# A change to a kernel

A Trainium2 kernel in raw Bass. Each change is traced through the code before it is run; then its result is given, and at the end why.

## The inputs

From the reference program:

~~~python
kernel_name = 'mk_adaln_d2_jaxref_r8_1da97c'
~~~

The reference program's inputs, by name, type and shape:

~~~text
L0_attn_x: float32 [8, 256, 128]
L0_attn_Wq: float32 [128, 128]
L0_attn_bq: float32 [128]
L0_attn_Wk: float32 [128, 128]
L0_attn_bk: float32 [128]
L0_attn_Wv: float32 [128, 128]
L0_attn_bv: float32 [128]
L0_attn_Wo: float32 [128, 128]
L0_attn_bo: float32 [128]
L0_ffn_router_w: float32 [16, 128]
L0_ffn_gate_up_proj: float32 [16, 128, 256]
L0_ffn_down_proj: float32 [16, 128, 128]
L0_ffn_shared_gate_w: float32 [512, 128]
L0_ffn_shared_up_w: float32 [512, 128]
L0_ffn_shared_down_w: float32 [128, 512]
L0_c: float32 [8, 128]
L0_wmod: float32 [128, 768]
L1_attn_W_Q: float32 [128, 128]
L1_attn_W_K: float32 [128, 128]
L1_attn_W_V: float32 [128, 128]
L1_attn_W_O: float32 [128, 128]
L1_ffn_w_gate: float32 [352, 128]
L1_ffn_w_up: float32 [352, 128]
L1_ffn_w_down: float32 [128, 352]
L1_c: float32 [8, 128]
L1_wmod: float32 [128, 768]
~~~

## The kernel

This version passes the check below. Parts that the changes do not touch are left out, as marked.

~~~python
from contextlib import ExitStack
import concourse.bass as bass
from concourse import mybir
ALU = mybir.AluOpType
ACT = mybir.ActivationFunctionType
AX_X = mybir.AxisListType.X
F32 = mybir.dt.float32
BF16 = mybir.dt.bfloat16
I32 = mybir.dt.int32
U32 = mybir.dt.uint32
ds = bass.ds
P = 128
NB, SEQ = 8, 256
TPB = SEQ // P
NT = NB * TPB
TOK = NB * SEQ
# ... lines 17 to 25 left out
BPT = P // BLK
# ... lines 27 to 29 left out
E, F = 16, 128
SF = 512
# ... lines 32 to 36 left out
W1 = 352
QB = 16
W1B = W1 // QB
LN_UNROLL = 8
ARENA = 25200
MAGIC = 1.5 * 2.0 ** 23
SA, CA, GA, SB, CB, GB = range(6)
def build(nc, x_in, ct_in, wmod_in, wattn0_in, bcol_in, brow_in, wattn1_in, router_in, wsh_in, wshd_in,
          wgu_in, wdn_in, ffn_up_in, ffn_down_in, out):
    with ExitStack() as ctx:
        def sb(name, shape, dt=F32):
            return ctx.enter_context(nc.sbuf_tensor(name, shape, dt))
        def sem(name):
            return ctx.enter_context(nc.semaphore(name))
        x = sb("x", [P, NT, P])
        hT = sb("hT", [P, TOK])
        h = sb("h", [P, NT, P])
        bc = sb("bc", [P, NB, 4, P])
        modc = sb("modc", [P, 2, 6, NB])
        modt = sb("modt", [P, 2, 2, NB])
        wattn = [sb(f"wattn{i}", [P, 4, P]) for i in range(2)]
        wmod = sb("wmod", [P, 2, 6, P])
# ... lines 59 to 62 left out
        ident = sb("ident", [P, P])
        identb = sb("identb", [P, P], BF16)
        stats = sb("stats", [P, NT, 6])
        lnt = sb("lnt", [P, 8, NT])
        xn = sb("xn", [P, 2, TPB, P])
        half = sb("half", [P, NT])
        weights = sb("weights", [P, 16 + 2 * SF + SF + E * 3 * F])
# ... lines 70 to 79 left out
            def take(self, n, dt=F32):
                words = n if dt in (F32, I32, U32) else (n + 1) // 2
                a = arena[:, self.at:self.at + words]
                self.at += words
                assert self.at <= ARENA, self.at
                return a if dt == F32 else a.bitcast(dt)
        ps = ctx.enter_context(nc.psum_tensor("ps", [P, 8, 512], F32))
        ps_nat = [ps[:, i, :] for i in (0, 1)]
        ps_t = [ps[:, 2:4, :].rearrange("p a n -> p (a n)"),
# ... lines 89 to 121 left out
        wu_nat = r.take(6 * P).rearrange("p (t k) -> p t k", t=6)
        wd_nat = r.take(W1)
        q_norm, q_magic = r.take(6 * P), r.take(6 * P)
        q_max, q_scale, q_inv = (r.take(6 * P // QB) for _ in range(3))
        expert = r.take(CAP, I32)
        assert r.at <= STACKS_AT
        r.at = STACKS_AT
# ... lines 129 to 146 left out
        r.at = STACKS_END
# ... lines 148 to 152 left out
        def sems(prefix, names="", **start):
            named = made.setdefault(prefix, {n: sem(f"{prefix}_{n}") for n in names.split()})
            return {**named, **{n + "0": start.get(n, 0) for n in named}}
# ... lines 156 to 160 left out
        mod = [sems(f"mod{i}", "col_mm col_read col_done bc_mm bc_read") for i in range(2)]
        LN_HALVES = NT // LN_UNROLL
        ln = [sems("ln", "stat fold root xn xn_free bank_free")]
        for i, xn_end in ((1, NT), (2, 2 * NT + LN_HALVES), (3, 3 * NT + LN_HALVES)):
            ln.append(sems("ln", stat=NT * i, fold=7 * i, root=i, xn=xn_end, xn_free=(NB + 2) * ((i + 1) // 2),
                            bank_free=(NB + 2) * ((i + 1) // 2)))
# ... lines 167 to 169 left out
        def pe_mod_columns(pe, L):
# ... lines 171 to 174 left out
            mm.then_inc(mod[L]["col_mm"], 1)
        def dve_mod_columns(dve, L):
            m = mod[L]
            dve.wait_ge(m["col_mm"], 1)
            dve.tensor_copy(modc[:, L].rearrange("p k b -> p (k b)"), ps_m[:, 0:6 * NB]).then_inc(m["col_read"], 1)
            dve.wait_ge(m["col_read"], 1)
            g, t1, t2 = modc[:, L, GA:GB + 1:3, :], modt[:, 0], modt[:, 1]
            scales = modc[:, L, CA:CB + 1:3, :]
            dve.tensor_scalar(scales, scales, 1.0, None, ALU.add).then_inc(m["col_done"], 1)
            dve.scalar_tensor_tensor(t1, g, -1.0, g, ALU.mult, ALU.max).then_inc(m["col_read"], 1)
            dve.tensor_scalar(t2, g, 0.0, 2.0, ALU.is_ge, ALU.mult).then_inc(m["col_read"], 1)
# ... lines 186 to 188 left out
            dve.scalar_tensor_tensor(g, t2, 1.0, t1, ALU.subtract, ALU.mult).then_inc(m["col_done"], 1)
        def pe_mod(pe, L):
            m = mod[L]
            pe.wait_ge(s_id, 4)
            pe.wait_ge(m["col_done"], 2)
            for b in range(NB):
                if b >= 2:
                    pe.wait_ge(m["bc_read"], b - 1)
                for n, kind in enumerate((GA, SB, CB)):
# ... lines 198 to 210 stand in the diff
            m = mod[L]
            for b in range(NB):
# ... lines 213 to 225 stand in the diff
                         x[:, ds(t, 1), :].rearrange("p a e -> p (a e)")).then_inc(s["stat"], 1)
        def dve_ln_stats(dve, s):
            with dve.Fori(0, NT // LN_UNROLL) as i:
                for j in range(LN_UNROLL):
                    dve_ln_tile_stats(dve, s, LN_UNROLL * i + j)
            dve_ln_fold(dve, s)
        def dve_ln_fold(dve, s):
            dve.wait_ge(s["stat"], s["stat0"] + NT)
            mean_e, var_e, mean_o, var_o = (stats[:, :, i] for i in (1, 2, 4, 5))
            mean2, mean, diff, varsum, sq, quarter, var = (lnt[:, i, :] for i in range(7))
            dve.tensor_tensor(mean2, mean_e, mean_o, ALU.add).then_inc(s["fold"], 1)
            dve.tensor_tensor(diff, mean_e, mean_o, ALU.subtract).then_inc(s["fold"], 1)
            dve.tensor_tensor(varsum, var_e, var_o, ALU.add).then_inc(s["fold"], 1)
            dve.wait_ge(s["fold"], s["fold0"] + 3)
            dve.tensor_scalar(mean, mean2, 0.5, None, ALU.mult).then_inc(s["fold"], 1)
            dve.tensor_tensor(sq, diff, diff, ALU.mult).then_inc(s["fold"], 1)
            dve.wait_ge(s["fold"], s["fold0"] + 5)
            dve.tensor_scalar(quarter, sq, 0.25, EPS, ALU.mult, ALU.add).then_inc(s["fold"], 1)
            dve.wait_ge(s["fold"], s["fold0"] + 6)
            dve.scalar_tensor_tensor(var, varsum, 1.0 / P, quarter, ALU.mult, ALU.add).then_inc(s["fold"], 1)
        def pool_ln_root(pool, s):
            pool.wait_ge(s_half, 1)
            pool.wait_ge(s["fold"], s["fold0"] + 7)
            pool.tensor_tensor(lnt[:, 7, :], lnt[:, 6, :], half[:], op=ALU.pow).then_inc(s["root"], 1)
        def dve_ln_apply(dve, s):
            dve.wait_ge(s["root"], s["root0"] + 1)
            with dve.Fori(0, NB // 4) as i:
                for c in range(4):
                    b, p = 4 * i + c, c % 2
                    dve.wait_ge(s["xn_free"], s["xn_free0"] + b + 1)
                    for k in range(TPB):
                        t = TPB * b + k
                        dve.tensor_scalar(xn[:, p, k, :], x[:, ds(t, 1), :].rearrange("p a e -> p (a e)"),
                                          lnt[:, 1, ds(t, 1)], lnt[:, 7, ds(t, 1)],
# ... lines 260 to 266 stand in the diff
                    b, p = 4 * i + c, c % 2
                    pe.wait_ge(s["xn"], s["xn0"] + TPB * b + TPB)
                    pe.wait_ge(s["bank_free"], s["bank_free0"] + b + 1)
                    for k in range(TPB):
                        tr = pe.transpose(ps_nat[p][:, k * P:(k + 1) * P], xn[:, p, k, :], ident[:])
                    tr.then_inc(s["xn_free"], 1)
        def act_ln_modulate(act, s, L):
            act.wait_ge(mod[L]["col_done"], 1)
            act.sem_inc(s["bank_free"], 2)
            with act.Fori(0, NB // 4) as i:
                for c in range(4):
                    b, p = 4 * i + c, c % 2
                    act.wait_ge(s["xn_free"], s["xn_free0"] + b + 3)
                    act.activation(hT[:, ds(b * SEQ, SEQ)], ps_nat[p][:, 0:SEQ], ACT.Identity,
                                   bias=modc[:, L, SA, ds(b, 1)],
                                   scale=modc[:, L, CA, ds(b, 1)]).then_inc(s["bank_free"], 1)
        def pe_project_qk(pe, s, L, k_src, i):
            if i == 0:
                pe.sem_inc(s["qk_free"], 4)
            for turn in range(2):
                c = 2 * i + turn
                pe.wait_ge(s["qk_free"], s["qk_free0"] + 4 * i + 2 * turn + 2)
                for side, src in ((0, hT), (1, k_src)):
                    pe.matmul(ps_t[turn][:, side * 512:side * 512 + 512], wattn[L][:, side, :],
                              src[:, ds(c * 512, 512)], start=True, stop=True).then_inc(s["qk_mm"], 1)
# ... lines 292 to 349 left out
        V_BANKS = [ps_nat[0], ps_nat[1], ps_pv, ps_m]
# ... lines 351 to 356 left out
        def dve_v_out(dve, s, L):
            for g in range(NT // 4):
                dve.wait_ge(s["v_mm"], s["v_mm0"] + g + 1)
                dst = v_nat[:, 4 * g:4 * g + 4, :]
                src = V_BANKS[g].rearrange("p (t e) -> p t e", t=4)
# ... lines 362 to 737 left out
        def sp_constants(sp, a):
            s = a.s
            sp.wait_ge(s["rows_zero"], s["rows_zero0"] + (5 if a.L == 0 else 9))
            for p in range(2):
# ... lines 742 to 744 left out
                if a.L == 1:
                    for n, st in enumerate((stack_k, stack_q)):
                        src = masks[0:BPT, n * 512:(n + 1) * 512].rearrange("p (g t) -> p g t", t=P)
# ... lines 748 to 794 left out
        moe = sems("moe", "zero zeroed weights consts h_ready hT_bank hT logit_mm router onehot count_mm "
# ... lines 796 to 800 left out
        def dve_ln_half(dve, s, ready, i):
            nb = LN_UNROLL // TPB
            for j in range(LN_UNROLL):
                t = LN_UNROLL * i + j
                dve.tensor_scalar(h[:, ds(t, 1), :].rearrange("p a e -> p (a e)"),
                                  x[:, ds(t, 1), :].rearrange("p a e -> p (a e)"),
                                  lnt[:, 1, ds(t, 1)], lnt[:, 7, ds(t, 1)], ALU.subtract, ALU.mult).then_inc(s["xn"], 1)
            hb = h[:, ds(LN_UNROLL * i, LN_UNROLL), :].rearrange("p (b t) e -> p b t e", b=nb)
            spread = lambda kind: bc[:, ds(nb * i, nb), kind, :].unsqueeze(2).to_broadcast([P, nb, TPB, P])
            dve.wait_ge(s["xn"], s["xn0"] + (LN_UNROLL + 1) * i + LN_UNROLL)
            dve.tensor_tensor(hb, hb, spread(2), ALU.mult).then_inc(s["xn"], 1)
            dve.wait_ge(s["xn"], s["xn0"] + (LN_UNROLL + 1) * i + LN_UNROLL + 1)
            dve.tensor_tensor(hb, hb, spread(1), ALU.add).then_inc(ready, 1)
# ... lines 814 to 876 left out
            dve.tensor_tensor(h_scaled, h[:], score.unsqueeze(2).to_broadcast([P, NT, P]), ALU.mult).then_inc(m["scaled"], 1)
        def dve_slots(dve):
            m = moe
            n = [6]
            def step(ins):
# ... lines 882 to 925 left out
            dve.tensor_tensor(by_batch(shared), by_batch(shared), gb, ALU.mult).then_inc(m["added"], 1)
            dve.wait_ge(m["added"], 1)
            dve.tensor_tensor(x[:], x[:], shared, ALU.add).then_inc(m["added"], 1)
# ... lines 929 to 932 left out
                dve.tensor_tensor(g, g, gb[:, i * NB // 2:(i + 1) * NB // 2], ALU.mult).then_inc(m["added"], 1)
                dve.wait_ge(m["added"], 2 * i + 3)
                dve.tensor_tensor(x[:, half_, :], x[:, half_, :], gathered[:, half_, :], ALU.add).then_inc(m["added"], 1)
            dve.wait_ge(m["added"], 6)
        def pe_shared(pe):
# ... lines 938 to 940 left out
            def down(c, f):
                pe.wait_ge(m["sh_act"], 4 * c + f + 1)
                if f == 0:
                    pe.wait_ge(m["sh_out"], c + 1)
                for k in range(4):
                    mm = pe.matmul(ps_pv[:, k * P:(k + 1) * P], shT[f][:, k * P:(k + 1) * P], w_shd[:, f, :],
                                   start=f == 0 and k == 0, stop=f == FT - 1, skip_group_check=True)
                mm.then_inc(m["down_mm"], 1)
# ... lines 949 to 999 left out
        class Item:
            def __init__(self, j, unroll, at):
                self.j, self.unroll, self.at = j, unroll, at
                self.i = unroll * j + at
            def buf(self, n):
                return self.at % n
            def turn(self, n):
                return self.unroll // n * self.j + self.at // n
            def reuses(self, n):
                return not isinstance(self.i, int) or self.i >= n
        def staged(eng, stages, items, unroll, head):
            depth = max(s[0] for s in stages)
            def step(j, c):
                for d, stage, *more in stages:
                    item = Item(j, unroll, c - d)
                    if not isinstance(item.i, int) or 0 <= item.i < items + sum(more):
                        stage(item)
            for j in range(head):
                for c in range(unroll):
                    step(j, c)
            with eng.Fori(head, items // unroll) as j:
                for c in range(unroll):
                    step(j, c)
            for i in range(items, items + depth):
                step(i // unroll, i % unroll)
# ... lines 1025 to 1043 left out
        def pe_experts(pe):
            m = moe
            def weights_of(w, t):
                _, es = nc.values_load_multi_w_load_instructions(
# ... lines 1048 to 1050 left out
            def t_in(t):
                p = t.buf(2)
                pe.wait_ge(m["slot_in"][t.buf(4)], 16 * (t.turn(4) + 1))
                if t.reuses(2):
                    pe.wait_ge(m["slot_T"], t.i - 1)
                for k in range(GT):
                    mm = pe.transpose(A_BANK[p][:, k, :], slot_in[t.buf(4)][:, k, :], ident[:])
                mm.then_inc(m["tA_mm"], 1)
            def gate_up(t):
                p = t.buf(2)
                w = weights_of(w_gu, t)
                pe.wait_ge(m["slot_T"], t.i + 1)
                if t.reuses(2):
                    pe.wait_ge(m["act"], t.i - 1)
                for k in range(GT):
                    mm = pe.matmul(G_BANK[p][:, k, :], slot_T[p][:, k, :], w[k], start=True, stop=True)
                mm.then_inc(m["gu_mm"], 1)
            def t_act(t):
                p = t.buf(2)
                pe.wait_ge(m["act"], t.i + 1)
                if t.reuses(2):
                    pe.wait_ge(m["ex_T"], t.i - 1)
                for k in range(GT):
                    mm = pe.transpose(B_BANK[p][:, k, :], ex_act[p][:, k, :], ident[:])
                mm.then_inc(m["tB_mm"], 1)
            def down(t):
                p = t.buf(2)
                w = weights_of(w_dn, t)
                pe.wait_ge(m["ex_T"], t.i + 1)
                if t.reuses(2):
                    pe.wait_ge(m["y"], t.i - 1)
                for k in range(GT):
                    mm = pe.matmul(Y_BANK[p][:, k, :], ex_T[p][:, k, :], w[k], start=True, stop=True)
                mm.then_inc(m["y_mm"], 1)
# ... lines 1085 to 1088 left out
        def act_experts(act):
            m = moe
            def silu(t):
                act.wait_ge(m["gu_mm"], t.i + 1)
                act.activation(ex_silu[t.buf(2)], G_BANK[t.buf(2)][:, :, 0:F], ACT.Silu).then_inc(m["silu"], 1)
# ... lines 1094 to 1099 left out
        def dve_experts(dve):
            m = moe
            def slot(t):
# ... lines 1103 to 1106 left out
            def gated(t):
                p = t.buf(2)
                dve.wait_ge(m["silu"], t.i + 1)
                if t.reuses(2):
                    dve.wait_ge(m["tB_mm"], t.i - 1)
                dve.tensor_tensor(ex_act[p], ex_silu[p], G_BANK[p][:, :, F:2 * F], ALU.mult).then_inc(m["act"], 1)
# ... lines 1113 to 1127 left out
        def pe_block_qk(pe):
            pe.wait_ge(sel["sum"], 1)
            pe.wait_ge(mod[1]["col_read"], 1)
            for side in range(2):
                mm = pe.matmul(ps_m[:, side * 64:side * 64 + 64], wattn[1][:, side, :], sums, start=True, stop=True)
# ... lines 1133 to 1138 left out
        def dve_select(dve):
# ... lines 1140 to 1150 left out
            blocks = lambda a: a.rearrange("p (b i n) -> p b i n", b=NB, i=NBLK)
            for i in range(NBLK):
                best = nc.values_load(best_at[i:i + 1, 0:1], engines=[mybir.EngineType.DVE], min_val=0, max_val=NBLK - 1,
                                      skip_runtime_bounds_check_because="the line above bounds it")
# ... lines 1155 to 1202 stand in the diff
            sp.dma_start(wu_nat[:, 5, :], ffn_up_in[2 * W1 - P:2 * W1, :]).then_inc(ffn["loaded"], 16)
            sp.dma_start(wd_nat, ffn_down_in).then_inc(ffn["loaded"], 16)
# ... lines 1205 to 1361 stand in the diff
                sp.dma_start(out[ds(t * PP, PP), :].rearrange("(t p) e -> p t e", p=P), x[:, ds(2 * t, 2), :]).then_inc(s_out, 16)
            sp.wait_ge(s_out, 16 * NPAIR)
        block = ctx.enter_context(nc.Block())
        @block.sync
        def _(sp):
            sp.dma_start(ct[:], ct_in).then_inc(s_in["ct"], 16)
            sp.dma_start(wmod[:, 0], wmod_in[:, 0]).then_inc(s_in["wmod"], 16)
            sp.dma_start(x[:], x_in.rearrange("(t p) e -> p t e", p=P)).then_inc(s_in["x"], 16)
            sp.dma_start(wattn[0][:], wattn0_in).then_inc(s_in["attn"], 16)
            sp.dma_start(bcol[:], bcol_in).then_inc(s_in["bias"], 16)
            sp.dma_start(brow[:], brow_in.unsqueeze(0).to_broadcast([P, 2, P])).then_inc(s_in["bias"], 16)
            for dst, src in ((w_router, router_in), (w_sh, wsh_in), (w_shd, wshd_in)):
                sp.dma_start(dst, src).then_inc(moe["weights"], 16)
# ... lines 1375 to 1378 left out
            sp.dma_start(wattn[1][:], wattn1_in).then_inc(s_in["attn"], 16)
# ... lines 1380 to 1385 left out
        def _(pool):
            pool.memset(half[:], -0.5).then_inc(s_half, 1)
            pool.memset(zeros[:], 0.0).then_inc(moe["zero"], 1)
            pool.memset(ident[:], 0.0).then_inc(s_id, 1)
            pool.memset(identb[:], 0.0).then_inc(s_id, 1)
            pool.wait_ge(s_id, 2)
            for m in (ident, identb):
                pool.affine_select(out=m[:], in_=m[:], compare_op=ALU.not_equal, fill=1.0, base=0,
                                   pattern=[[-1, P]], channel_multiplier=1).then_inc(s_id, 1)
            pool_ln_root(pool, ln[0])
            pool_constants(pool, att[0])
            pool_attention(pool, att[0])
            pool_ln_root(pool, ln[1])
# ... lines 1399 to 1404 left out
            pool_ln_root(pool, ln[2])
            pool_attention(pool, att[1])
            pool_ln_root(pool, ln[3])
            pool_ffn(pool)
        @block.scalar
# ... lines 1410 to 1416 stand in the diff
                act_split(act, att[0].s, 0, i)
# ... lines 1418 to 1426 stand in the diff
            act_attention(act, att[1])
            act_ffn(act)
        @block.vector
        def _(dve):
            dve_mod_columns(dve, 0)
            dve.wait_ge(s_in["x"], 16)
            dve_ln_stats(dve, ln[0])
            dve_ln_apply(dve, ln[0])
            dve_split(dve, att[0].s, 0)
            dve.wait_ge(s_in["bias"], 32)
# ... lines 1437 to 1439 left out
            dve_ln_fold(dve, ln[1])
            dve.wait_ge(ln[1]["root"], ln[1]["root0"] + 1)
            with dve.Fori(0, LN_HALVES) as i:
                dve_ln_half(dve, ln[1], moe["h_ready"], i)
# ... lines 1444 to 1448 left out
            dve_ln_stats(dve, ln[2])
            dve_ln_apply(dve, ln[2])
# ... lines 1451 to 1456 left out
            dve_ln_fold(dve, ln[3])
            dve_ffn(dve)
        @block.tensor
# ... lines 1460 to 1466 stand in the diff
            pe_project_qk(pe, att[0].s, 0, hT, 0)
            pe_project_v(pe, att[0].s, 0, hT)
            pe_project_qk(pe, att[0].s, 0, hT, 1)
            pe.wait_ge(att[0].s["v_read"], NT // 4)
            pe_attention(pe, att[0])
            pe_shared(pe)
# ... lines 1473 to 1481 stand in the diff
            pe.wait_ge(sel["copied"], NBLK)
            pe_project_qk(pe, att[1].s, 1, h_sel, 0)
            pe_project_v(pe, att[1].s, 1, h_sel)
            pe_project_qk(pe, att[1].s, 1, h_sel, 1)
            pe.wait_ge(att[1].s["v_read"], att[1].s["v_read0"] + NT // 4)
            pe_attention(pe, att[1])
            pe_ffn(pe)
def lay_out(inputs):
# ... lines 1490 to 1493 left out
    packed = {
        "x": a["L0_attn_x"].reshape(TOK, P),
        "ct": st(a["L0_c"].T, a["L1_c"].T),
        "wmod": st(a["L0_wmod"].reshape(P, 6, P), a["L1_wmod"].reshape(P, 6, P)),
# ... lines 1498 to 1522 left out
~~~

## The check

Each version is built for the chip and then run in the instruction-level simulator with its race detector on. The run must end, and the outputs must be finite and agree with the reference within bounds. A version can fail by a data race, a semaphore race, a deadlock, NaN or inf, wrong values, a read of memory that it has not written, or a refusal by the build. The simulator fills memory that was never written with NaN and refuses most reads of bytes that still belong to an earlier tile. The race detector takes semaphore waits and drains, with what follows from them, as order. Queue order serves between TensorE's matmuls and transposes, except in the row-tile case below; on another engine it does not order a compute instruction's write after an earlier compute instruction's read, whatever the distance. It also counts as data races, when nothing orders them, two engines on one PSUM bank and 32-partition quadrant, reads included; two matmuls from different row tiles of one tiling mode into one bank and quadrant; and two Pool instructions in which different Q7 cores both read or both write the same 16 partitions, the cores being counted from each operand's start partition. A wait on an engine's compute instruction covers its earlier compute instructions. Most reads of SBUF or PSUM bytes last written under another tensor's name are refused, padding included.

## Change 1, to the kernel above

~~~diff
--- before.py
+++ after.py
@@ -198,13 +198,14 @@
                     mm = pe.matmul(ps_nat[b % 2][:, n * P:(n + 1) * P], modc[:, L, kind, b:b + 1].to_broadcast([P, P]),
                                    ident[:], start=True, stop=True)
                 mm.then_inc(m["bc_mm"], 1)
-        def pe_mod_gb(pe, L):
+        def pe_mod_kind(pe, L, kind, done):
             m = mod[L]
             for g in range(2):
-                pe.wait_ge(m["bc_read"], NB - 1 + g)
+                if done:
+                    pe.wait_ge(m["bc_read"], done - 1 + g)
                 for b in range(4):
                     mm = pe.matmul(ps_nat[g][:, b * P:(b + 1) * P],
-                                   modc[:, L, GB, 4 * g + b:4 * g + b + 1].to_broadcast([P, P]), ident[:],
+                                   modc[:, L, kind, 4 * g + b:4 * g + b + 1].to_broadcast([P, P]), ident[:],
                                    start=True, stop=True)
                 mm.then_inc(m["bc_mm"], 1)
         def act_mod(act, L):
@@ -213,13 +214,11 @@
                 act.wait_ge(m["bc_mm"], b + 1)
                 act.activation(bc[:, b, 0:3, :], ps_nat[b % 2][:, 0:3 * P].rearrange("p (k e) -> p k e", k=3), ACT.Copy)\
                    .then_inc(m["bc_read"], 1)
-        def act_mod_gb(act, L):
+        def act_mod_kind(act, L, slot, done):
             m = mod[L]
-            if L:
-                act.wait_ge(moe["added"], 5)
             for g in range(2):
-                act.wait_ge(m["bc_mm"], NB + g + 1)
-                act.activation(bc[:, 4 * g:4 * g + 4, 3, :], ps_nat[g].rearrange("p (b e) -> p b e", b=4), ACT.Copy)\
+                act.wait_ge(m["bc_mm"], done + g + 1)
+                act.activation(bc[:, 4 * g:4 * g + 4, slot, :], ps_nat[g].rearrange("p (b e) -> p b e", b=4), ACT.Copy)\
                    .then_inc(m["bc_read"], 1)
         def dve_ln_tile_stats(dve, s, t):
             dve.bn_stats(stats[:, ds(t, 1), :].rearrange("p a s -> p (a s)"),
@@ -260,7 +259,7 @@
                                           ALU.subtract, ALU.mult).then_inc(s["xn"], 1)
         def pe_ln_transpose(pe, s, L):
             pe.wait_ge(s_id, 4)
-            pe.wait_ge(mod[L]["bc_read"], NB + 2)
+            pe.wait_ge(mod[L]["bc_read"], 2 if L else NB + 2)
             pe.sem_inc(s["xn_free"], 2)
             with pe.Fori(0, NB // 4) as i:
                 for c in range(4):
@@ -1155,48 +1154,53 @@
                 dve.tensor_copy(blocks(h_sel)[:, :, i, :],
                                 blocks(hT[:])[:, :, ds(best, 1), :].rearrange("p b i n -> p b (i n)"))\
                    .then_inc(sel["copied"], 1)
-        ffn = sems("ffn", "loaded q_step w_rounded h_rounded a_rounded wq wT_mm wT h_ready aq_step hq tA_mm xT gu_mm silu act aq tB_mm aT down y added")
+        ffn = sems("ffn", "loaded w_step wq wT_mm wT diag wd_mm wdT nmr xhat xT_mm hT h_mm max scale inv h_norm h_sq h_magic h_sum "
+                   "h_rounded hq qT_mm qT gu_mm silu act a_norm a_sq a_magic a_sum a_rounded aq aT_mm aT down added")
         s_out = sem("out_stored")
-        wuT = wmod[:, 0, :, :].rearrange("p k e -> p (k e)")[:, 0:2 * W1]
-        wdT = wattn[0][:, 0:3, :]
+        NPAIR = NT // 2
+        PP, PW = 2 * P, 2 * W1
+        wuT = wmod[:, 0, :, :].rearrange("p k e -> p (k e)")[:, 0:PW]
+        wdT = weights[:, 2048:2048 + NB * 3 * P].rearrange("p (b f e) -> p b f e", b=NB, f=3)
         r = Region()
-        PW, PP = 2 * W1, 2 * P
-        h_norm, h_magic, hq, xT = ([r.take(PP) for _ in range(2)] for _ in range(4))
-        h_max, h_scale, h_inv = ([r.take(PP // QB) for _ in range(2)] for _ in range(3))
-        f_silu, f_act, f_q, f_norm, f_magic = ([r.take(PW) for _ in range(2)] for _ in range(5))
-        f_max, f_scale, f_inv = ([r.take(PW // QB) for _ in range(2)] for _ in range(3))
+        wd_diag = [weights[:, 5120 + i * P:5120 + (i + 1) * P] for i in range(2)]
+        nmr = r.take(NT)
+        f_x, f_hT, h_sq, hq, xT = ([r.take(PP) for _ in range(2)] for _ in range(5))
+        h_magic = [r.take(PP, BF16) for _ in range(2)]
+        f_magic = [r.take(PW, BF16) for _ in range(2)]
+        h_norm, h_sum = ([r.take(PP) for _ in range(3)] for _ in range(2))
+        NBK = (PW + PP) // QB
+        f_max, f_scale, f_inv = ([r.take(NBK) for _ in range(4)] for _ in range(3))
+        f_silu, f_act, f_sq, f_q = ([r.take(PW) for _ in range(2)] for _ in range(4))
+        f_norm, f_sum = ([r.take(PW) for _ in range(2)] for _ in range(2))
         aT = [r.take(6 * P).rearrange("p (t f n) -> p t f n", t=2, f=3) for _ in range(2)]
-        f_y = [r.take(PP) for _ in range(2)]
-        Q_STEPS = 7
-        def fp4(eng, *operands):
-            blk = lambda a: a.rearrange("p (n k) -> p n k", k=QB)
-            C = 1.5 * 2.0 ** 22
-            wide = lambda a: a.unsqueeze(2).to_broadcast([P, a.shape[-1], QB])
-            for k in range(Q_STEPS):
-                for src, norm, magic, mx_, scale, inv, step, n0 in operands:
-                    if k:
-                        eng.wait_ge(step, n0 + k)
-                    if k == 0:
-                        ins = eng.tensor_reduce(mx_, blk(src), AX_X, ALU.max, apply_absolute_value=True)
-                    elif k == 1:
-                        ins = eng.tensor_scalar(scale, mx_, 1.0 / 6.0, 1e-12, ALU.mult, ALU.max)
-                    elif k == 2:
-                        ins = eng.reciprocal(inv, scale)
-                    elif k == 3:
-                        ins = eng.scalar_tensor_tensor(blk(norm), blk(src), 1.0 - 2.0 ** -21, wide(inv), ALU.mult, ALU.mult)
-                    elif k == 4:
-                        ins = eng.tensor_scalar(magic.bitcast(I32), norm.bitcast(I32), 0x7F800000, None, ALU.bitwise_and)
-                    elif k == 5:
-                        ins = eng.tensor_scalar(magic, magic, 1.0, C, ALU.max, ALU.mult)
-                    else:
-                        ins = eng.tensor_tensor(norm, norm, magic, ALU.add)
-                    ins.then_inc(step, 1)
-        def scaled(eng, out_, norm, magic, scale, rounded, n):
-            blk = lambda a: a.rearrange("p (n k) -> p n k", k=QB)
-            eng.tensor_tensor(norm, norm, magic, op=ALU.subtract).then_inc(rounded, 1)
-            eng.wait_ge(rounded, n)
-            n = norm.shape[-1] // QB
-            return eng.tensor_tensor(blk(out_), blk(norm), scale.unsqueeze(2).to_broadcast([P, n, QB]), op=ALU.mult)
+        Q_STEPS = 8
+        SHRINK = 1.0 - 2.0 ** -21
+        GROW = 2.0 ** 22 - 4.0
+        FLOOR = 1.5 * 2.0 ** 22
+        CURVE = (2.0 ** 23 / 12.0) ** 0.5
+        BASE = 2.0 ** 24 / 3.0
+        def blocks_of(a):
+            return a.rearrange("p (n k) -> p n k", k=QB)
+        def widen(a):
+            return a.unsqueeze(2).to_broadcast([P, a.shape[-1], QB])
+        def fp4(eng, src, norm, magic, mx_, scale, inv, step, n0):
+            eng.tensor_reduce(mx_, blocks_of(src), AX_X, ALU.max, apply_absolute_value=True).then_inc(step, 1)
+            eng.wait_ge(step, n0 + 1)
+            eng.tensor_scalar(scale, mx_, 1.0 / 6.0, 1e-12, ALU.mult, ALU.max).then_inc(step, 1)
+            eng.wait_ge(step, n0 + 2)
+            eng.reciprocal(inv, scale).then_inc(step, 1)
+            eng.wait_ge(step, n0 + 3)
+            eng.scalar_tensor_tensor(blocks_of(norm), blocks_of(src), SHRINK, widen(inv), ALU.mult, ALU.mult).then_inc(step, 1)
+            eng.wait_ge(step, n0 + 4)
+            eng.scalar_tensor_tensor(magic, norm, -1.0, norm, ALU.mult, ALU.max).then_inc(step, 1)
+            eng.wait_ge(step, n0 + 5)
+            eng.tensor_scalar(magic, magic, GROW, FLOOR, ALU.mult, ALU.max).then_inc(step, 1)
+            eng.wait_ge(step, n0 + 6)
+            eng.tensor_tensor(norm, norm, magic, ALU.add).then_inc(step, 1)
+            eng.wait_ge(step, n0 + 7)
+            eng.tensor_tensor(norm, norm, magic, ALU.subtract).then_inc(step, 1)
+            eng.wait_ge(step, n0 + 8)
+            return eng.tensor_tensor(blocks_of(src), blocks_of(norm), widen(scale), ALU.mult)
         def sp_ffn_weights(sp):
             sp.wait_ge(att[0].s["misc_read"], att[0].misc(NB - 1, "wo") + 1)
             sp.dma_start(wu_nat[:, 0:5, :], ffn_up_in[0:5 * P, :].rearrange("(t p) k -> p t k", p=P)).then_inc(ffn["loaded"], 16)
@@ -1205,157 +1209,275 @@
         def dve_ffn_weights(dve):
             f = ffn
             dve.wait_ge(f["loaded"], 48)
-            wu = wu_nat.rearrange("p t k -> p (t k)")
-            fp4(dve, (wu, q_norm, q_magic, q_max, q_scale, q_inv, f["q_step"], 0))
-            dve.wait_ge(f["q_step"], Q_STEPS)
-            scaled(dve, wu, q_norm, q_magic, q_scale, f["w_rounded"], 1).then_inc(f["wq"], 1)
+            fp4(dve, wu_nat.rearrange("p t k -> p (t k)"), q_norm, q_magic, q_max, q_scale, q_inv, f["w_step"], 0)\
+                .then_inc(f["wq"], 1)
             dve.wait_ge(f["wq"], 1)
-            qn, qm, qx, qs, qi = q_norm[:, 0:W1], q_magic[:, 0:W1], q_max[:, 0:W1B], q_scale[:, 0:W1B], q_inv[:, 0:W1B]
-            fp4(dve, (wd_nat, qn, qm, qx, qs, qi, f["q_step"], Q_STEPS))
-            dve.wait_ge(f["q_step"], 2 * Q_STEPS)
-            scaled(dve, wd_nat, qn, qm, qs, f["w_rounded"], 2).then_inc(f["wq"], 1)
+            fp4(dve, wd_nat, q_norm[:, 0:W1], q_magic[:, 0:W1], q_max[:, 0:W1B], q_scale[:, 0:W1B], q_inv[:, 0:W1B],
+                f["w_step"], Q_STEPS).then_inc(f["wq"], 1)
         def pe_ffn_weights(pe):
             f = ffn
             pe.wait_ge(f["wq"], 2)
             for t in range(6):
                 mm = pe.transpose(ps_t[0][:, t * P:(t + 1) * P], wu_nat[:, t, :], ident[:])
             mm.then_inc(f["wT_mm"], 1)
-            for t in range(3):
-                w = min(P, W1 - t * P)
-                mm = pe.transpose(ps_t[1][0:w, t * P:(t + 1) * P], wd_nat[:, t * P:t * P + w], ident[:])
-            mm.then_inc(f["wT_mm"], 1)
+            for b in range(NB):
+                pe.wait_ge(f["diag"], b + 1)
+                if b >= 2:
+                    pe.wait_ge(f["wdT"], 2 * b - 2)
+                for t in range(3):
+                    w = min(P, W1 - t * P)
+                    mm = pe.matmul(ps_t[1][0:w, (b % 2) * 512 + t * P:(b % 2) * 512 + (t + 1) * P],
+                                   wd_nat[:, t * P:t * P + w], wd_diag[b % 2], start=True, stop=True)
+                mm.then_inc(f["wd_mm"], 1)
         def act_ffn_weights(act):
             f = ffn
+            def diagonal(b):
+                if b >= 2:
+                    act.wait_ge(f["wd_mm"], b - 1)
+                act.activation(wd_diag[b % 2], ident[:], ACT.Copy, scale=modc[:, 1, GB, b:b + 1]).then_inc(f["diag"], 1)
             act.wait_ge(f["wT_mm"], 1)
             act.activation(wuT[:, 0:512], ps_t[0][:, 0:512], ACT.Copy).then_inc(f["wT"], 1)
             act.activation(wuT[:, 512:576], ps_t[0][:, 512:576], ACT.Copy).then_inc(f["wT"], 1)
             act.activation(wuT[:, 576:704], ps_t[0][:, 5 * P:6 * P], ACT.Copy).then_inc(f["wT"], 1)
-            act.wait_ge(f["wT_mm"], 2)
-            act.activation(wdT[:, 0:2, :], ps_t[1][:, 0:2 * P].rearrange("p (f e) -> p f e", f=2), ACT.Copy).then_inc(f["wT"], 1)
-            act.activation(wdT[0:W1 - 2 * P, 2, :], ps_t[1][0:W1 - 2 * P, 2 * P:3 * P], ACT.Copy).then_inc(f["wT"], 1)
-        NPAIR = NT // 2
-        FA, FY = ps[:, 0, 0:PP], ps[:, 1, 0:PP]
+            act.wait_ge(mod[1]["col_done"], 2)
+            diagonal(0)
+            diagonal(1)
+            for b in range(NB):
+                at = (b % 2) * 512
+                act.wait_ge(f["wd_mm"], b + 1)
+                act.activation(wdT[:, b, 0:2, :], ps_t[1][:, at:at + 2 * P].rearrange("p (f e) -> p f e", f=2), ACT.Copy)\
+                   .then_inc(f["wdT"], 1)
+                act.activation(wdT[0:W1 - 2 * P, b, 2, :], ps_t[1][0:W1 - 2 * P, at + 2 * P:at + 3 * P], ACT.Copy)\
+                   .then_inc(f["wdT"], 1)
+                if b + 2 < NB:
+                    diagonal(b + 2)
+        F_XT, F_QT = ps[:, 0, 0:PP], ps[:, 0, PP:2 * PP]
+        F_H = ps[:, 1, 0:PP]
         FGU = ps[:, 2:6, :].rearrange("p (t a) n -> p t a n", t=2)
         FB = ps[:, 6:8, :]
+        F_Y = FB[:, :, 3 * P:4 * P]
         def pairs(a):
             return a.rearrange("p (t n) -> p t n", t=2)
         def pe_ffn(pe):
             f = ffn
-            def t_in(t):
-                p = t.buf(2)
-                pe.wait_ge(f["hq"], t.i + 1)
-                pe.wait_ge(f["xT"], t.i)
+            def x_T(t):
+                pe.wait_ge(f["xhat"], 2 * t + 2)
+                if t:
+                    pe.wait_ge(f["hT"], t)
+                if t >= 3:
+                    pe.wait_ge(f["qT"], t - 2)
                 for n in range(2):
-                    mm = pe.transpose(FA[:, n * P:(n + 1) * P], hq[p][:, n * P:(n + 1) * P], ident[:])
-                mm.then_inc(f["tA_mm"], 1)
+                    mm = pe.transpose(F_XT[:, n * P:(n + 1) * P], f_x[t % 2][:, n * P:(n + 1) * P], ident[:])
+                mm.then_inc(f["xT_mm"], 1)
+            def h_back(t):
+                pe.wait_ge(f["hT"], t + 1)
+                if t:
+                    pe.wait_ge(f["h_norm"], t)
+                for n in range(2):
+                    mm = pe.transpose(F_H[:, n * P:(n + 1) * P], f_hT[t % 2][:, n * P:(n + 1) * P], ident[:])
+                mm.then_inc(f["h_mm"], 1)
+            def q_T(t):
+                pe.wait_ge(f["hq"], t + 1)
+                pe.wait_ge(f["hT"], min(t + 3, NPAIR))
+                if t:
+                    pe.wait_ge(f["qT"], t)
+                for n in range(2):
+                    mm = pe.transpose(F_QT[:, n * P:(n + 1) * P], hq[t % 2][:, n * P:(n + 1) * P], ident[:])
+                mm.then_inc(f["qT_mm"], 1)
             def gate_up(t):
-                p = t.buf(2)
-                pe.wait_ge(f["xT"], t.i + 1)
-                pe.wait_ge(f["act"], t.i)
+                pe.wait_ge(f["qT"], t + 1)
+                if t:
+                    pe.wait_ge(f["act"], t)
                 for n in range(2):
                     for a in range(2):
-                        mm = pe.matmul(FGU[:, n, a, 0:W1], xT[p][:, n * P:(n + 1) * P], wuT[:, a * W1:(a + 1) * W1],
+                        mm = pe.matmul(FGU[:, n, a, 0:W1], xT[t % 2][:, n * P:(n + 1) * P], wuT[:, a * W1:(a + 1) * W1],
                                        start=True, stop=True)
                 mm.then_inc(f["gu_mm"], 1)
-            def t_act(t):
-                pe.wait_ge(f["aq"], t.i + 1)
-                pe.wait_ge(f["aT"], 2 * t.i)
+            def a_T(t):
+                pe.wait_ge(f["aq"], t + 1)
+                if t:
+                    pe.wait_ge(f["added"], t)
                 for n in range(2):
                     for c in range(3):
                         w = min(P, W1 - c * P)
                         mm = pe.transpose(FB[0:w, n, c * P:(c + 1) * P],
-                                          f_q[t.buf(2)][:, n * W1 + c * P:n * W1 + c * P + w], ident[:])
-                mm.then_inc(f["tB_mm"], 1)
+                                          f_q[t % 2][:, n * W1 + c * P:n * W1 + c * P + w], ident[:])
+                mm.then_inc(f["aT_mm"], 1)
             def down(t):
-                pe.wait_ge(f["aT"], 2 * t.i + 2)
-                pe.wait_ge(f["y"], t.i)
+                pe.wait_ge(f["aT"], 2 * t + 2)
                 for n in range(2):
                     for c in range(3):
                         w = min(P, W1 - c * P)
-                        mm = pe.matmul(FY[:, n * P:(n + 1) * P], aT[t.buf(2)][0:w, n, c, :], wdT[0:w, c, :],
+                        mm = pe.matmul(F_Y[:, n, :], aT[t % 2][0:w, n, c, :], wdT[0:w, t, c, :],
                                        start=c == 0, stop=c == 2)
                 mm.then_inc(f["down"], 1)
-            pe.wait_ge(f["wT"], 5)
-            staged(pe, [(0, t_in), (0, gate_up), (2, t_act), (2, down)], NPAIR, 2, 2)
+            pe.wait_ge(f["wT"], 3)
+            pe.wait_ge(f["wdT"], 2 * NB)
+            x_T(0)
+            h_back(0)
+            for s in range(NPAIR + 4):
+                if s + 1 < NPAIR:
+                    x_T(s + 1)
+                if 0 <= s - 1 < NPAIR:
+                    q_T(s - 1)
+                    gate_up(s - 1)
+                if s + 1 < NPAIR:
+                    h_back(s + 1)
+                if 0 <= s - 3 < NPAIR:
+                    a_T(s - 3)
+                    down(s - 3)
         def act_ffn(act):
             f = ffn
-            def x_T(t):
-                act.wait_ge(f["tA_mm"], t.i + 1)
-                if t.reuses(2):
-                    act.wait_ge(f["gu_mm"], t.i - 1)
-                act.activation(xT[t.buf(2)], FA, ACT.Copy).then_inc(f["xT"], 1)
+            def normal(t):
+                for n in range(2):
+                    if t >= 2 and n == 0:
+                        act.wait_ge(f["xT_mm"], t - 1)
+                    act.activation(f_x[t % 2][:, n * P:(n + 1) * P], x[:, 2 * t + n, :], ACT.Identity,
+                                   bias=nmr[:, 2 * t + n:2 * t + n + 1], scale=lnt[:, 7, 2 * t + n:2 * t + n + 1])\
+                       .then_inc(f["xhat"], 1)
+            def modulate(t):
+                act.wait_ge(f["xT_mm"], t + 1)
+                if t >= 2:
+                    act.wait_ge(f["h_mm"], t - 1)
+                act.activation(f_hT[t % 2], F_XT, ACT.Identity, bias=modc[:, 1, SB, t:t + 1], scale=modc[:, 1, CB, t:t + 1])\
+                   .then_inc(f["hT"], 1)
+            def h_magic_(t):
+                act.wait_ge(f["h_norm"], t + 1)
+                if t >= 2:
+                    act.wait_ge(f["hq"], t - 1)
+                act.activation(h_sq[t % 2], h_norm[t % 3], ACT.Square, scale=CURVE).then_inc(f["h_sq"], 1)
+                act.wait_ge(f["h_sq"], t + 1)
+                act.activation(h_magic[t % 2], h_sq[t % 2], ACT.Copy, bias=BASE).then_inc(f["h_magic"], 1)
+            def q_T(t):
+                act.wait_ge(f["qT_mm"], t + 1)
+                if t >= 2:
+                    act.wait_ge(f["gu_mm"], t - 1)
+                act.activation(xT[t % 2], F_QT, ACT.Copy).then_inc(f["qT"], 1)
             def silu(t):
-                act.wait_ge(f["gu_mm"], t.i + 1)
-                if t.reuses(2):
-                    act.wait_ge(f["act"], t.i - 1)
-                act.activation(pairs(f_silu[t.buf(2)]), FGU[:, :, 0, 0:W1], ACT.Silu).then_inc(f["silu"], 1)
+                act.wait_ge(f["gu_mm"], t + 1)
+                if t >= 2:
+                    act.wait_ge(f["act"], t - 1)
+                act.activation(pairs(f_silu[t % 2]), FGU[:, :, 0, 0:W1], ACT.Silu).then_inc(f["silu"], 1)
+            def a_magic(t):
+                act.wait_ge(f["a_norm"], t + 1)
+                if t >= 2:
+                    act.wait_ge(f["aq"], t - 1)
+                act.activation(f_sq[t % 2], f_norm[t % 2], ACT.Square, scale=CURVE).then_inc(f["a_sq"], 1)
+                act.wait_ge(f["a_sq"], t + 1)
+                act.activation(f_magic[t % 2], f_sq[t % 2], ACT.Copy, bias=BASE).then_inc(f["a_magic"], 1)
             def a_T(t):
-                act.wait_ge(f["tB_mm"], t.i + 1)
-                if t.reuses(2):
-                    act.wait_ge(f["down"], t.i - 1)
-                act.activation(aT[t.buf(2)][:, :, 0:2, :], FB[:, :, 0:2 * P].rearrange("p t (f n) -> p t f n", f=2),
+                act.wait_ge(f["aT_mm"], t + 1)
+                if t >= 2:
+                    act.wait_ge(f["down"], t - 1)
+                act.activation(aT[t % 2][:, :, 0:2, :], FB[:, :, 0:2 * P].rearrange("p t (f n) -> p t f n", f=2),
                                ACT.Copy).then_inc(f["aT"], 1)
                 rest_ = W1 - 2 * P
-                act.activation(aT[t.buf(2)][0:rest_, :, 2, :], FB[0:rest_, :, 2 * P:3 * P], ACT.Copy).then_inc(f["aT"], 1)
-            staged(act, [(0, x_T), (0, silu), (2, a_T)], NPAIR, 2, 2)
+                act.activation(aT[t % 2][0:rest_, :, 2, :], FB[0:rest_, :, 2 * P:3 * P], ACT.Copy).then_inc(f["aT"], 1)
+            act.wait_ge(f["nmr"], 1)
+            normal(0)
+            normal(1)
+            modulate(0)
+            for s in range(NPAIR + 4):
+                if s + 1 < NPAIR:
+                    modulate(s + 1)
+                if s + 2 < NPAIR:
+                    normal(s + 2)
+                if 0 <= s - 1 < NPAIR:
+                    q_T(s - 1)
+                if s < NPAIR:
+                    h_magic_(s)
+                if 0 <= s - 2 < NPAIR:
+                    a_magic(s - 2)
+                if 0 <= s - 1 < NPAIR:
+                    silu(s - 1)
+                if 0 <= s - 3 < NPAIR:
+                    a_T(s - 3)
+        AB, HB = slice(0, PW // QB), slice(PW // QB, NBK)
         def dve_ffn(dve):
             f = ffn
-            def quantise(t):
-                a = Item(t.j, t.unroll, t.at - 2)
-                with_h = not isinstance(t.i, int) or t.i < NPAIR
-                with_a = not isinstance(a.i, int) or a.i >= 0
-                operands = []
+            def add(t):
+                dve.wait_ge(f["down"], t + 1)
+                xt = x[:, 2 * t:2 * t + 2, :]
+                dve.tensor_tensor(xt, F_Y, xt, ALU.add).then_inc(f["added"], 1)
+            dve.wait_ge(ln[3]["root"], ln[3]["root0"] + 1)
+            dve.scalar_tensor_tensor(nmr, lnt[:, 1, :], -1.0, lnt[:, 7, :], ALU.mult, ALU.mult).then_inc(f["nmr"], 1)
+            for s in range(NPAIR + 4):
+                h, a, q = s, s - 2, s % 4
+                with_h, with_a = h < NPAIR, 0 <= a < NPAIR
+                n = (1 if with_h else 0) + (1 if with_a else 0)
+                if n:
+                    cols = slice(0 if with_a else PW // QB, NBK if with_h else PW // QB)
+                    if with_h:
+                        dve.wait_ge(f["h_mm"], h + 1)
+                        if s >= 4:
+                            dve.wait_ge(f["hq"], s - 3)
+                        dve.tensor_reduce(f_max[q][:, HB], blocks_of(F_H), AX_X, ALU.max, apply_absolute_value=True)\
+                           .then_inc(f["max"], 1)
+                    if with_a:
+                        dve.wait_ge(f["silu"], a + 1)
+                        if a >= 2:
+                            dve.wait_ge(f["a_norm"], a - 1)
+                        dve.tensor_tensor(pairs(f_act[a % 2]), pairs(f_silu[a % 2]), FGU[:, :, 1, 0:W1], ALU.mult)\
+                           .then_inc(f["act"], 1)
+                        dve.wait_ge(f["act"], a + 1)
+                        if s >= 6:
+                            dve.wait_ge(f["aq"], a - 3)
+                        dve.tensor_reduce(f_max[q][:, AB], blocks_of(f_act[a % 2]), AX_X, ALU.max,
+                                          apply_absolute_value=True).then_inc(f["max"], 1)
+                    done = min(s + 1, NPAIR) + max(0, min(s - 1, NPAIR))
+                    dve.wait_ge(f["max"], done)
+                    dve.tensor_scalar(f_scale[q][:, cols], f_max[q][:, cols], 1.0 / 6.0, 1e-12, ALU.mult, ALU.max)\
+                       .then_inc(f["scale"], 1)
+                    dve.wait_ge(f["scale"], s + 1)
+                    dve.reciprocal(f_inv[q][:, cols], f_scale[q][:, cols]).then_inc(f["inv"], 1)
+                    dve.wait_ge(f["inv"], s + 1)
+                    if with_h:
+                        dve.scalar_tensor_tensor(blocks_of(h_norm[h % 3]), blocks_of(F_H), SHRINK, widen(f_inv[q][:, HB]),
+                                                 ALU.mult, ALU.mult).then_inc(f["h_norm"], 1)
+                    if with_a:
+                        if a >= 2:
+                            dve.wait_ge(f["a_sum"], a - 1)
+                        dve.scalar_tensor_tensor(blocks_of(f_norm[a % 2]), blocks_of(f_act[a % 2]), SHRINK,
+                                                 widen(f_inv[q][:, AB]), ALU.mult, ALU.mult).then_inc(f["a_norm"], 1)
+                if 0 <= s - 4 < NPAIR:
+                    add(s - 4)
+                if with_h:
+                    dve.wait_ge(f["h_magic"], h + 1)
+                    if h >= 3:
+                        dve.wait_ge(f["hq"], h - 2)
+                    dve.tensor_tensor(h_sum[h % 3], h_magic[h % 2], h_norm[h % 3], ALU.subtract)\
+                       .then_inc(f["h_sum"], 1)
                 if with_a:
-                    p = a.buf(2)
-                    dve.wait_ge(f["silu"], a.i + 1)
-                    dve.tensor_tensor(pairs(f_act[p]), pairs(f_silu[p]), FGU[:, :, 1, 0:W1], ALU.mult).then_inc(f["act"], 1)
-                    if a.reuses(2):
-                        dve.wait_ge(f["aq"], a.i - 1)
-                    dve.wait_ge(f["act"], a.i + 1)
-                    operands.append((f_act[p], f_norm[p], f_magic[p], f_max[p], f_scale[p], f_inv[p],
-                                     f["aq_step"], Q_STEPS * a.i))
-                if with_h:
-                    p = t.buf(2)
-                    if t.reuses(2):
-                        dve.wait_ge(f["hq"], t.i - 1)
-                    operands.append((h[:].rearrange("p t e -> p (t e)")[:, ds(t.i * PP, PP)], h_norm[p], h_magic[p],
-                                     h_max[p], h_scale[p], h_inv[p], f["q_step"], Q_STEPS * t.i + 2 * Q_STEPS))
-                fp4(dve, *operands)
-            def gated(t):
-                dve.wait_ge(f["down"], t.i + 1)
-                if t.reuses(2):
-                    dve.wait_ge(f["added"], t.i - 1)
-                dve.tensor_tensor(pairs(f_y[t.buf(2)]), pairs(FY), bc[:, ds(t.i, 1), 3, :].to_broadcast([P, 2, P]),
-                                  ALU.mult).then_inc(f["y"], 1)
-            def quantise_next(t):
-                if not isinstance(t.i, int) or t.i > 0:
-                    quantise(t)
-            dve.wait_ge(ln[3]["root"], ln[3]["root0"] + 1)
-            for i in range(LN_HALVES):
-                dve_ln_half(dve, ln[3], f["h_ready"], i)
-                dve.wait_ge(f["h_ready"], i + 1)
-                if i == 0:
-                    quantise(Item(0, 2, 0))
-            staged(dve, [(0, quantise_next, 2), (4, gated)], NPAIR, 2, 3)
+                    dve.wait_ge(f["a_magic"], a + 1)
+                    if a >= 2:
+                        dve.wait_ge(f["aq"], a - 1)
+                    dve.tensor_tensor(f_sum[a % 2], f_magic[a % 2], f_norm[a % 2], ALU.subtract)\
+                       .then_inc(f["a_sum"], 1)
         def pool_ffn(pool):
             f = ffn
             def h_out(t):
-                p = t.buf(2)
-                pool.wait_ge(f["q_step"], Q_STEPS * t.i + 3 * Q_STEPS)
-                if t.reuses(2):
-                    pool.wait_ge(f["tA_mm"], t.i - 1)
-                scaled(pool, hq[p], h_norm[p], h_magic[p], h_scale[p], f["h_rounded"], t.i + 1).then_inc(f["hq"], 1)
+                pool.wait_ge(f["h_sum"], t + 1)
+                pool.tensor_tensor(h_sum[t % 3], h_magic[t % 2], h_sum[t % 3], op=ALU.subtract)\
+                    .then_inc(f["h_rounded"], 1)
+                pool.wait_ge(f["h_rounded"], t + 1)
+                if t >= 2:
+                    pool.wait_ge(f["qT_mm"], t - 1)
+                pool.tensor_tensor(blocks_of(hq[t % 2]), blocks_of(h_sum[t % 3]), widen(f_scale[t % 4][:, HB]), op=ALU.mult)\
+                    .then_inc(f["hq"], 1)
             def a_out(t):
-                p = t.buf(2)
-                pool.wait_ge(f["aq_step"], Q_STEPS * t.i + Q_STEPS)
-                if t.reuses(2):
-                    pool.wait_ge(f["tB_mm"], t.i - 1)
-                scaled(pool, f_q[p], f_norm[p], f_magic[p], f_scale[p], f["a_rounded"], t.i + 1).then_inc(f["aq"], 1)
-            def add(t):
-                pool.wait_ge(f["y"], t.i + 1)
-                xt = x[:, ds(2 * t.i, 2), :]
-                pool.tensor_tensor(xt, xt, pairs(f_y[t.buf(2)]), op=ALU.add).then_inc(f["added"], 1)
-            staged(pool, [(0, h_out), (2, a_out), (4, add)], NPAIR, 2, 3)
+                pool.wait_ge(f["a_sum"], t + 1)
+                pool.tensor_tensor(f_sum[t % 2], f_magic[t % 2], f_sum[t % 2], op=ALU.subtract)\
+                    .then_inc(f["a_rounded"], 1)
+                pool.wait_ge(f["a_rounded"], t + 1)
+                if t >= 2:
+                    pool.wait_ge(f["aT_mm"], t - 1)
+                pool.tensor_tensor(blocks_of(f_q[t % 2]), blocks_of(f_sum[t % 2]), widen(f_scale[(t + 2) % 4][:, AB]), op=ALU.mult)\
+                    .then_inc(f["aq"], 1)
+            for s in range(NPAIR + 2):
+                if s < NPAIR:
+                    h_out(s)
+                if s >= 2:
+                    a_out(s - 2)
         def sp_out(sp):
             with sp.Fori(0, NPAIR) as t:
                 sp.wait_ge(ffn["added"], t + 1)
@@ -1410,7 +1532,7 @@
         def _(act):
             act_mod_silu(act)
             act_mod(act, 0)
-            act_mod_gb(act, 0)
+            act_mod_kind(act, 0, 3, NB)
             act_ln_modulate(act, ln[0], 0)
             act.wait_ge(s_in["bias"], 32)
             for i in range(2):
@@ -1418,9 +1540,8 @@
             act_attention(act, att[0])
             act_shared(act)
             act_experts(act)
-            act_mod(act, 1)
+            act_mod_kind(act, 1, 0, 0)
             act_ffn_weights(act)
-            act_mod_gb(act, 1)
             act_ln_modulate(act, ln[2], 1)
             for i in range(2):
                 act_split(act, att[1].s, 1, i)
@@ -1460,7 +1581,7 @@
         def _(pe):
             pe_mod_columns(pe, 0)
             pe_mod(pe, 0)
-            pe_mod_gb(pe, 0)
+            pe_mod_kind(pe, 0, GB, NB)
             pe_ln_transpose(pe, ln[0], 0)
             pe.wait_ge(s_in["attn"], 16)
             pe.wait_ge(ln[0]["bank_free"], NB + 2)
@@ -1473,9 +1594,9 @@
             pe_experts(pe)
             pe.wait_ge(moe["y"], NGROUP)
             pe_mod_columns(pe, 1)
-            pe_mod(pe, 1)
+            pe.wait_ge(mod[1]["col_done"], 2)
+            pe_mod_kind(pe, 1, GA, 0)
             pe_ffn_weights(pe)
-            pe_mod_gb(pe, 1)
             pe_ln_transpose(pe, ln[2], 1)
             pe.wait_ge(s_in["attn"], 32)
             pe_block_qk(pe)
~~~

### Trace

1. Hunks in order.
 - `pe_mod_kind`/`act_mod_kind` generalise the GB pass: ps_nat[0..1], `bc` slot, `bc_mm`, `bc_read`. The `added` 5 wait is removed.
 - `pe_ln_transpose` waits for `bc_read` 2 on layer 1.
 - New `ffn` semaphores and arena takes; `wdT` moves to `weights` 2048:5120 and `wd_diag` to 5120:5376.
 - `fp4` is rewritten. The weight path builds eight gated copies of the down weights (banks 4, 5).
 - The FFN pipeline is rewritten on PE, ACT, DVE and Pool, banks 0 to 7.
 - Callers follow, with layer 1 only computing GA.

2. Layer 1 modulation. PE waits for `col_done` 2, writes both ps_nat banks, and increments `bc_mm` to 1 and 2. ACT waits for 1 and 2 and writes `bc` slot 0. `pe_ln_transpose` waits for `bc_read` 2, so both banks have been read. Does dropping `added` 5 expose slot 3? Layer 1 no longer writes slot 3; the FFN takes SB, CB and GB from `modc`. Slots 1 and 2 of layer 0 also stay intact. Any other reader waiting on `bc_read` would be in left-out lines.

3. Space. In words: 16 + 10·256 + 256 + 704 + 6·256 + 12·60 + 8·704 + 4·704 + 1536 = 15776, under 25200. `weights` holds 16+1024+512+6144 = 7696 columns and the new views end at 5376. They overlap expert weights. ACT writes them only after `wT_mm` 1, which PE raises after its expert matmuls. The tensor name stays `weights`.

4. `fp4` counts. Eight increments run from max to the final subtract, matching `Q_STEPS = 8`; the second call starts at 8. Each read-after-write on DVE has its wait, and `wq` 1 separates the calls. Rounding uses |n|·(2^22−4) floored at 1.5·2^22. n=1.75 gives 7340025 with ulp 0.5, n=2.5 gives 10485750 with ulp 1, n=5 gives 20971500 with ulp 2: steps 0.5, 1, 2, as FP4 needs. Ties there land on 2, 2 and 4, and SHRINK keeps most values off ties. Just above 2, magic 2^23−8 still yields 2.

5. Activation magic in BF16: is it too coarse? BASE + n²·2^23/12 gives 5592405 at 0, 2^23 at 2, 2^24 at 4, about 30.8M at 6. BF16 spacing below 2^23 is 32768, so only |n| from about 1.994 to 2.012 snaps to 2^23, where either ulp rounds to 2. Near 4 the snap is about 3.994 to 4.012, also yielding 4. `magic - norm` is fp32, and `magic - sum` returns the rounded norm with its sign. BF16 values have even fp32 mantissas, so ties agree too.

6. Gated weights. `wd_nat` as stationary and diag(g) as moving give wd[e,w]·g[e] with w on partitions. For b≥2, PE waits for `wdT` 2b−2, meaning both copies of b−2. `diagonal(b)` waits for `wd_mm` b−1, meaning matmul b−2. At b=7: `diag` 8, `wdT` 12. Even and odd b use banks 4 and 5. Earlier bank 5 readers lie behind `moe["y"]` NGROUP. NPAIR = NB = 8 and a pair is one batch, so `wdT[..., t, ...]` matches. Who later reuses `wd_nat`'s arena bytes stands in left-out lines, so that cannot be settled here.

7. Bank 0 holds both F_XT and F_QT. Can PE write one while ACT reads the other? At step s, `x_T(s+1)` waits for `hT` s+1 and, from t=3, `qT` t−2 = s−1, covering the last q_T(s−2). Then `q_T(s-1)` waits for `hT` s+2, so modulate(s+1) has read. At s=8, min gives 8. No overlap remains.

8. Other banks. F_H: `h_back(t)` waits for `h_norm` t. FGU: ACT reads banks 2 and 4, then DVE reads 3 and 5; `gate_up(t)` waits for `act` t, which follows `silu`. Banks 6, 7: `a_T(t)` waits for `added` t; `down` waits for `aT` 2t+2; DVE adds after `down`. Accumulation is sequential per bank, no other start falls inside, and `F_Y` columns 384:512 miss the transposes. The add has one PSUM input.

9. DVE counts. s=0: `max` 1; s=2: formula 3+1=4, increments 1+1+2=4; s=9: 8+8=16. `scale` and `inv` reach s+1 each step through 9. f_scale slot reuse: HB waits for `hq` s−3, AB for `aq` a−3 from s=6.

10. Does `h_norm[h % 3]` get overwritten before h_sum(h−3) has read it? No wait for `h_sum` itself precedes that write. At step h−1 DVE waited for `h_magic` h; ACT's item h−1 had waited for `hq` h−2; Pool's item h−3 had waited for `h_sum` h−2. That chain covers the read. ACT's Square of h−3 is covered by `h_magic` as well.

11. Remaining buffers. `f_norm` waits for `a_sum` a−1; `f_act` for `a_norm` a−1; `h_sum` for `hq` h−2; `f_sum` for `aq` a−1. `h_magic`/`h_sq` wait for `hq` t−1, the `f_` pair for `aq` t−1. `hq`, `f_q`, `xT`, `aT`, `f_x`, `f_hT` wait for the t−2 consumer. ACT's reads of `lnt` and `x` follow `nmr`, behind DVE's root wait. The add into x follows `down`, hence `xhat`.

12. Hang? At step s, PE x_T(s+1) needs ACT work of s−1; modulate(s+1) then frees q_T(s−1), which needs Pool item s−1 and so DVE step s−1. gate_up(s−1) needs ACT's q_T and DVE `act` s−1, preceded by silu(s−2) and h_back(s), both from step s−1. a_T(s−3) needs add(s−4), which DVE runs before waiting for `h_magic`; down(s−4) is from PE step s−1. DVE's later waits need ACT step s up to a_magic, which needs no later DVE work. Last: a_T(7) at s=10, add(7) at s=11, `added` 8 for the store. No cycle.

13. Operand legality. Copy takes an immediate bias or a [P,1] scale, and the Trainium skill's ScalarE page allows scale as a per-partition pointer. BF16 is written only to SBUF. Pool touches only SBUF. `ffn` grows from 22 to 37 semaphores; the total is not printed.

14. Weighing. No fault follows from the printed lines. The riskiest new accesses are bank 0, closed by `min(t + 3, NPAIR)` with `qT` t−2, and the `h_norm` ring of three, closed through `h_magic` and `hq`. What remains is the left-out reuse of `wd_nat` and small numeric shifts. The forecast is that the version passes.

Verdict before the run: it passes the check (chance of passing: 80 in 100).

### Result

The version passed the check.

## Why change 1 passed

A near version was refused by the build:

~~~text
ValueError: I-1045: Engine Pool is invalid for TensorScalarPtr instruction. Must be DVE. A scalar_tensor_tensor runs only on the Vector engine (DVE), and the compiler refuses the program. Use nc.vector.scalar_tensor_tensor
  line 1496, in build: @block.gpsimd
  line 1519, in _: pool_ffn(pool)
  line 1467, in pool_ffn: h_out(s)
  line 1449, in h_out: pool.scalar_tensor_tensor(h_sum[t % 3], h_abs[t % 2], FLOOR, h_sum[t % 3], ALU.max, ALU.subtract)\
~~~

From that version to this one (the hunks that bear on the fault; 9 others are left out):

~~~diff
--- before.py
+++ after.py
@@ -1163,18 +1163,21 @@
         wdT = weights[:, 2048:2048 + NB * 3 * P].rearrange("p (b f e) -> p b f e", b=NB, f=3)
         r = Region()
-        wd_diag = [r.take(P) for _ in range(2)]
+        wd_diag = [weights[:, 5120 + i * P:5120 + (i + 1) * P] for i in range(2)]
         nmr = r.take(NT)
-        f_x, f_hT, h_abs, hq, xT = ([r.take(PP) for _ in range(2)] for _ in range(5))
+        f_x, f_hT, h_sq, hq, xT = ([r.take(PP) for _ in range(2)] for _ in range(5))
+        h_magic = [r.take(PP, BF16) for _ in range(2)]
+        f_magic = [r.take(PW, BF16) for _ in range(2)]
         h_norm, h_sum = ([r.take(PP) for _ in range(3)] for _ in range(2))
         NBK = (PW + PP) // QB
         f_max, f_scale, f_inv = ([r.take(NBK) for _ in range(4)] for _ in range(3))
-        f_silu, f_act, f_abs, f_q = ([r.take(PW) for _ in range(2)] for _ in range(4))
+        f_silu, f_act, f_sq, f_q = ([r.take(PW) for _ in range(2)] for _ in range(4))
         f_norm, f_sum = ([r.take(PW) for _ in range(2)] for _ in range(2))
         aT = [r.take(6 * P).rearrange("p (t f n) -> p t f n", t=2, f=3) for _ in range(2)]
-        f_r = r.take(PW)
-        Q_STEPS = 7
+        Q_STEPS = 8
         SHRINK = 1.0 - 2.0 ** -21
         GROW = 2.0 ** 22 - 4.0
         FLOOR = 1.5 * 2.0 ** 22
+        CURVE = (2.0 ** 23 / 12.0) ** 0.5
+        BASE = 2.0 ** 24 / 3.0
         def blocks_of(a):
             return a.rearrange("p (n k) -> p n k", k=QB)
@@ -1335,9 +1342,11 @@
                 act.activation(f_hT[t % 2], F_XT, ACT.Identity, bias=modc[:, 1, SB, t:t + 1], scale=modc[:, 1, CB, t:t + 1])\
                    .then_inc(f["hT"], 1)
-            def h_abs_(t):
+            def h_magic_(t):
                 act.wait_ge(f["h_norm"], t + 1)
                 if t >= 2:
                     act.wait_ge(f["hq"], t - 1)
-                act.activation(h_abs[t % 2], h_norm[t % 3], ACT.Abs, scale=GROW).then_inc(f["h_abs"], 1)
+                act.activation(h_sq[t % 2], h_norm[t % 3], ACT.Square, scale=CURVE).then_inc(f["h_sq"], 1)
+                act.wait_ge(f["h_sq"], t + 1)
+                act.activation(h_magic[t % 2], h_sq[t % 2], ACT.Copy, bias=BASE).then_inc(f["h_magic"], 1)
             def q_T(t):
                 act.wait_ge(f["qT_mm"], t + 1)
@@ -1350,9 +1359,11 @@
                     act.wait_ge(f["act"], t - 1)
                 act.activation(pairs(f_silu[t % 2]), FGU[:, :, 0, 0:W1], ACT.Silu).then_inc(f["silu"], 1)
-            def a_abs(t):
+            def a_magic(t):
                 act.wait_ge(f["a_norm"], t + 1)
                 if t >= 2:
                     act.wait_ge(f["aq"], t - 1)
-                act.activation(f_abs[t % 2], f_norm[t % 2], ACT.Abs, scale=GROW).then_inc(f["a_abs"], 1)
+                act.activation(f_sq[t % 2], f_norm[t % 2], ACT.Square, scale=CURVE).then_inc(f["a_sq"], 1)
+                act.wait_ge(f["a_sq"], t + 1)
+                act.activation(f_magic[t % 2], f_sq[t % 2], ACT.Copy, bias=BASE).then_inc(f["a_magic"], 1)
             def a_T(t):
                 act.wait_ge(f["aT_mm"], t + 1)
@@ -1432,14 +1443,14 @@
                     add(s - 4)
                 if with_h:
-                    dve.wait_ge(f["h_abs"], h + 1)
+                    dve.wait_ge(f["h_magic"], h + 1)
                     if h >= 3:
                         dve.wait_ge(f["hq"], h - 2)
-                    dve.scalar_tensor_tensor(h_sum[h % 3], h_abs[h % 2], FLOOR, h_norm[h % 3], ALU.max, ALU.subtract)\
+                    dve.tensor_tensor(h_sum[h % 3], h_magic[h % 2], h_norm[h % 3], ALU.subtract)\
                        .then_inc(f["h_sum"], 1)
                 if with_a:
-                    dve.wait_ge(f["a_abs"], a + 1)
+                    dve.wait_ge(f["a_magic"], a + 1)
                     if a >= 2:
                         dve.wait_ge(f["aq"], a - 1)
-                    dve.scalar_tensor_tensor(f_sum[a % 2], f_abs[a % 2], FLOOR, f_norm[a % 2], ALU.max, ALU.subtract)\
+                    dve.tensor_tensor(f_sum[a % 2], f_magic[a % 2], f_norm[a % 2], ALU.subtract)\
                        .then_inc(f["a_sum"], 1)
         def pool_ffn(pool):
@@ -1447,5 +1458,5 @@
             def h_out(t):
                 pool.wait_ge(f["h_sum"], t + 1)
-                pool.scalar_tensor_tensor(h_sum[t % 3], h_abs[t % 2], FLOOR, h_sum[t % 3], ALU.max, ALU.subtract)\
+                pool.tensor_tensor(h_sum[t % 3], h_magic[t % 2], h_sum[t % 3], op=ALU.subtract)\
                     .then_inc(f["h_rounded"], 1)
                 pool.wait_ge(f["h_rounded"], t + 1)
@@ -1456,10 +1467,10 @@
             def a_out(t):
                 pool.wait_ge(f["a_sum"], t + 1)
-                pool.scalar_tensor_tensor(f_r, f_abs[t % 2], FLOOR, f_sum[t % 2], ALU.max, ALU.subtract)\
+                pool.tensor_tensor(f_sum[t % 2], f_magic[t % 2], f_sum[t % 2], op=ALU.subtract)\
                     .then_inc(f["a_rounded"], 1)
                 pool.wait_ge(f["a_rounded"], t + 1)
                 if t >= 2:
                     pool.wait_ge(f["aT_mm"], t - 1)
-                pool.tensor_tensor(blocks_of(f_q[t % 2]), blocks_of(f_r), widen(f_scale[(t + 2) % 4][:, AB]), op=ALU.mult)\
+                pool.tensor_tensor(blocks_of(f_q[t % 2]), blocks_of(f_sum[t % 2]), widen(f_scale[(t + 2) % 4][:, AB]), op=ALU.mult)\
                     .then_inc(f["aq"], 1)
             for s in range(NPAIR + 2):
~~~

The rule comes from the message: `scalar_tensor_tensor` runs only on the Vector engine. The near version's Pool code computed `max(h_abs, FLOOR) - h_sum` in one such instruction, and the build stopped at `h_out`. The same form stood in `a_out`, which the message does not reach.

Here Pool issues `pool.tensor_tensor(h_sum[t % 3], h_magic[t % 2], h_sum[t % 3], op=ALU.subtract)`, which needs no floor. ACT supplies a finished magic number through `ACT.Square` with `CURVE`, then `ACT.Copy` with `bias=BASE`. Its range makes the max unnecessary: n=0 gives about 5592405, already above 2^22. n=2 gives 2^23 and n=4 gives 2^24, so the fp32 steps are 0.5, 1 and 2.

BF16 storage rounds most magic values, but it moves one onto an edge between two steps only for |n| of roughly 1.994 to 2.012 and 3.994 to 4.012, where the result is 2 or 4 either way. DVE and Pool subtract from the same stored magic, so its rounding cancels. `act.wait_ge(f["hq"], t - 1)` keeps each `h_magic` slot until Pool has used it; the `aq` wait does the same for `f_magic`.

On a chip. No chip run of this version is shown, and a pass in the simulator leaves that open.

The trace in hindsight. The forecast was right. Step 5 is central: it shows why the ACT-made BF16 magic can replace the floored value. Recounted: 15776 words, 7696 columns, 37 semaphores, `max` 4 at s=2 and 16 at s=9, `wdT` 12 at b=7.

Step 13 says "Pool touches only SBUF" but never asks whether each Pool instruction form exists there, which is what the near version failed on; the printed `tensor_tensor` lines answer it.

Steps 1 and 6 rest partly on left-out lines for banks 4 and 5, as does step 6 for reuse of the `wd_nat` bytes. The pass settles both for the check, and the semaphore total of step 13.

To carry over. When arithmetic moves to Pool, check the instruction form as well as the memory: a fused `scalar_tensor_tensor` is refused there. If an operand is precomputed elsewhere to allow plain `tensor_tensor`, check that it still supplies the dropped floor and the right rounding step in each range.
